# A change to a kernel

A Trainium2 kernel in raw Bass. Each change is traced through the code before it is run; then its result is given, and at the end why.

## The inputs

The reference program's inputs, by name, type and shape:

~~~text
L0_attn_a_x: float32 [4, 1024, 128]
L0_attn_a_Wq: float32 [128, 128]
L0_attn_a_Wk: float32 [128, 128]
L0_attn_a_Wv: float32 [128, 128]
L0_attn_a_Wo: float32 [128, 128]
L0_attn_b_Wq: float32 [128, 128]
L0_attn_b_bq: float32 [128]
L0_attn_b_Wk: float32 [128, 128]
L0_attn_b_bk: float32 [128]
L0_attn_b_Wv: float32 [128, 128]
L0_attn_b_bv: float32 [128]
L0_attn_b_Wa: float32 [16, 128]
L0_attn_b_ba: float32 [16]
L0_attn_b_Wb: float32 [16, 128]
L0_attn_b_bb: float32 [16]
L0_attn_b_conv_q: float32 [128, 1, 4]
L0_attn_b_conv_k: float32 [128, 1, 4]
L0_attn_b_conv_v: float32 [128, 1, 4]
L0_attn_b_Wo: float32 [128, 128]
L0_attn_b_bo: float32 [128]
L0_ffn_gate_w: float32 [128, 8]
L0_ffn_w1: float32 [8, 128, 256]
L0_ffn_w2: float32 [8, 256, 128]
L0_ffn_w3: float32 [8, 128, 256]
~~~

## The kernel

This version passes the check below. Parts that the changes do not touch are left out, as marked.

~~~python
from contextlib import ExitStack
import concourse.bass as bass
from concourse import mybir
F32 = mybir.dt.float32
BF16 = mybir.dt.bfloat16
ALU = mybir.AluOpType
ACT = mybir.ActivationFunctionType
AX = mybir.AxisListType
P = 128
H = 16
D = P // H
B = 4
S = 1024
N = B * S
NT = N // P
TB = S // P
CH = 512
NC_ = N // CH
CT = CH // P
LN_EPS = 1e-5
L2_EPS = 1e-6
NPART = 3
K1 = D + 1
R_ALL = NPART * NPART * K1
R_MAX = 96
R_END = R_MAX + NPART
GH = 4
NQ = H // GH
E, F = 8, 256
MF = F // P
VW = D + 1
class Count:
    def __init__(self, eng, sem, start=0):
        self.eng, self.sem, self.n = eng, sem, start
    def done(self, ins):
        ins.then_inc(self.sem, 1)
        self.n = self.n + 1
        self.eng.wait_ge(self.sem, self.n)
def wait_used(eng, sem, value):
    if not (isinstance(value, int) and value <= 0):
        eng.wait_ge(sem, value)
def repeat(eng, n, body):
    body(0)
    with eng.Fori(1, n) as i:
        body(i)
def chunk_pairs(eng, body):
    body(0, False)
    with eng.Fori(1, NC_ // 2 - 1) as i:
        body(i, False)
    body(NC_ // 2 - 1, True)
class Mem:
    def __init__(self, nc, ctx, phase):
        self.nc, self.ctx, self.phase, self.used = nc, ctx, phase, []
    def sb(self, name, shape, dt=F32):
        return self.ctx.enter_context(self.nc.sbuf_tensor(f"{self.phase}_{name}", shape, dt))
    def ps(self, name, shape, dt=F32):
        return self.ctx.enter_context(self.nc.psum_tensor(f"{self.phase}_{name}", shape, dt))
    def sem(self, name):
        s = self.ctx.enter_context(self.nc.semaphore(f"{self.phase}_{name}"))
        self.used.append(s)
        return s
    def sems(self, name, n):
        return [self.sem(f"{name}{i}") for i in range(n)]
    def block(self):
        self.ctx.callback(self.clear)
        return self.ctx.enter_context(self.nc.Block())
    def clear(self):
        numbers = sorted(s.num for s in self.used)
        with self.nc.Block() as block:
            @block.sync
            def _(sp):
                first = last = numbers[0]
                for n in numbers[1:] + [-1]:
                    if n == last + 1:
                        last = n
                        continue
                    sp.sem_clear(range(first, last + 1))
                    first = last = n
# ... lines 79 to 139 left out
        def _(pe):
            pe.wait_ge(s_id, 1)
            pe.wait_ge(s_w, 16 * 10)
            for i in range(8):
                mm = pe.transpose(turned_ps[i // 4][:, (i % 4) * P:(i % 4 + 1) * P], raw[:, i, :], g.ident[:, :])
            mm.then_inc(s_turned, 1)
            pe.transpose(gates_ps[:, 0:48], gates[:, :], g.ident[0:48, 0:48]).then_inc(s_turned, 1)
# ... lines 147 to 157 left out
                                         headmean[:, :, :].unsqueeze(3).to_broadcast([P, 2, H, D]), ALU.subtract))
            for b in range(B):
                dve.wait_ge(s_x[b], 16)
                for t in range(TB):
                    bn_stats_of(nc, g, b * TB + t)
            dve.tensor_scalar(g.wT[:, 0, :], g.wT[:, 0, :], 1.0 / D, None, ALU.mult)
def bn_stats_of(nc, g, tile):
    if isinstance(tile, int):
        return nc.vector.bn_stats(g.stats[:, tile, :], g.x[:, tile, :])
    one = bass.ds(tile, 1)
    return nc.vector.bn_stats(g.stats[:, one, :].rearrange("p o s -> p (o s)"),
                              g.x[:, one, :].rearrange("p o c -> p (o c)"))
def layer_norm_scales(nc, g, phase):
    with ExitStack() as ctx:
        m = Mem(nc, ctx, phase)
        msum = m.sb("msum", [P, NT])
        mdiff = m.sb("mdiff", [P, NT])
        m2 = m.sb("m2", [P, NT])
        var = m.sb("var", [P, NT])
        std = m.sb("std", [P, NT])
        eps = m.sb("eps", [P, 1])
        s_eps = m.sem("eps")
        s_chain = m.sem("chain")
        s_var = m.sem("var")
        s_std = m.sem("std")
        s_rstd = m.sem("rstd")
        block = m.block()
        @block.vector
        def _(dve):
            dve.memset(eps[:, :], LN_EPS).then_inc(s_eps, 1)
            chain = Count(dve, s_chain)
            stats = g.stats
            dve.tensor_tensor(msum[:, :], stats[:, :, 1], stats[:, :, 4], ALU.add)
            chain.done(dve.tensor_tensor(mdiff[:, :], stats[:, :, 1], stats[:, :, 4], ALU.subtract))
            dve.tensor_tensor(m2[:, :], stats[:, :, 2], stats[:, :, 5], ALU.add)
            chain.done(dve.scalar_tensor_tensor(out=var[:, :], in0=mdiff[:, :], scalar=0.25 * P,
                                                in1=mdiff[:, :], op0=ALU.mult, op1=ALU.mult))
            dve.tensor_tensor(var[:, :], var[:, :], m2[:, :], ALU.add).then_inc(s_var, 1)
            dve.wait_ge(s_std, 1)
            dve.reciprocal(g.rstd[:, :], std[:, :]).then_inc(s_rstd, 1)
            dve.wait_ge(s_rstd, 1)
            dve.scalar_tensor_tensor(out=g.nmr[:, :], in0=msum[:, :], scalar=-0.5, in1=g.rstd[:, :],
                                     op0=ALU.mult, op1=ALU.mult)
        @block.scalar
        def _(act):
            act.wait_ge(s_eps, 1)
            act.wait_ge(s_var, 1)
            act.activation(std[:, :], var[:, :], ACT.Sqrt, bias=eps[:, :], scale=1.0 / P).then_inc(s_std, 1)
def project_qkv(nc, g, scr):
    with ExitStack() as ctx:
        m = Mem(nc, ctx, "qkv")
        xn = m.sb("xn", [P, 2, CT, P])
        xnT = m.sb("xnT", [P, 2, CH])
        parts = [m.sb(f"parts_{w}", [P, 2, NPART, CH], BF16) for w in "qk"]
        square = [m.sb(f"square_{w}", [P, 2, CH]) for w in "qk"]
        rest = [m.sb(f"rest_{w}", [P, 2, CH]) for w in "qk"]
        vparts = m.sb("vparts", [48, 2, NPART, CH], BF16)
        vrest = m.sb("vrest", [48, 2, CH])
        ps_x = m.ps("ps_x", [P, CH])
        ps_qk = [[m.ps(f"ps_{w}{p}", [P, CH]) for p in range(2)] for w in "qk"]
        ps_v = m.ps("ps_v", [P, CH])
        ps_var = m.ps("ps_var", [P, CH])
        s_xn = m.sems("xn", 2)
        s_turn = m.sems("turned", 2)
        s_xnT = m.sems("xnT", 2)
        s_proj = [m.sems(f"proj_{w}", 2) for w in "qk"]
        s_v = m.sems("v", 2)
        s_vout = m.sems("v_out", 2)
        s_sq = [m.sems(f"square_{w}", 2) for w in "qk"]
        s_p1 = [m.sems(f"part1_{w}", 2) for w in "qk"]
        s_r = [m.sems(f"rest_{w}", 2) for w in "qk"]
        s_p2 = [m.sems(f"part2_{w}", 2) for w in "qk"]
        s_p3 = [m.sems(f"part3_{w}", 2) for w in "qk"]
        s_var = m.sems("var", 2)
        s_v1 = m.sems("vpart1_", 2)
        s_vr = m.sems("vrest", 2)
        s_v2 = m.sems("vpart2_", 2)
        s_v3 = m.sems("vpart3_", 2)
        s_out = m.sems("stored", 2)
        s_ones = m.sem("ones")
        NDMA = 4
        block = m.block()
        @block.gpsimd
        def _(pool):
            pool.memset(g.v1[:, :, :, D:VW], 1.0).then_inc(s_ones, 1)
            n = 1
            for op in (*g.q_op, *g.k_op):
                pool.wait_ge(s_ones, n)
                pool.memset(op[64:P, :, :].bitcast(mybir.dt.uint32), 0).then_inc(s_ones, 1)
                n += 1
            for op in g.k_op:
                pool.wait_ge(s_ones, n)
                pool.memset(op[R_MAX:R_END, :, :], 1.0).then_inc(s_ones, 1)
                n += 1
        @block.scalar
        def _(act):
            def normalise(i, p):
                wait_used(act, s_turn[p], i)
                for t in range(CT):
                    tile = (2 * i + p) * CT + t
                    ins = act.activation(xn[:, p, t, :], g.x[:, bass.ds(tile, 1), :], ACT.Identity,
                                         bias=g.nmr[:, bass.ds(tile, 1)], scale=g.rstd[:, bass.ds(tile, 1)])
                ins.then_inc(s_xn[p], 1)
            normalise(0, 0)
            def body(i, last):
                for p in range(2):
                    if not (last and p == 1):
                        normalise(i + p, 1 - p)
                    wait_used(act, s_out[p], 16 * NDMA * i)
                    for w in range(2):
                        act.wait_ge(s_proj[w][p], i + 1)
                        wait_used(act, s_var[p], i)
                        act.activation(square[w][:, p, :], ps_qk[w][p][:, :], ACT.Square).then_inc(s_sq[w][p], 1)
                        act.activation(parts[w][:, p, 0, :], ps_qk[w][p][:, :], ACT.Copy).then_inc(s_p1[w][p], 1)
                    for w in range(2):
                        act.wait_ge(s_r[w][p], i + 1)
                        act.activation(parts[w][:, p, 1, :], rest[w][:, p, :], ACT.Copy).then_inc(s_p2[w][p], 1)
                    act.wait_ge(s_var[p], i + 1)
                    act.activation(vparts[:, p, 0, :], ps_var[0:48, :], ACT.Copy).then_inc(s_v1[p], 1)
                    act.wait_ge(s_vr[p], i + 1)
                    act.activation(vparts[:, p, 1, :], vrest[:, p, :], ACT.Copy).then_inc(s_v2[p], 1)
            chunk_pairs(act, body)
        @block.tensor
        def _(pe):
            def turn(i, p):
                pe.wait_ge(s_xn[p], i + 1)
                wait_used(pe, s_xnT[1 - p], i + p)
                for t in range(CT):
                    mm = pe.transpose(ps_x[:, t * P:(t + 1) * P], xn[:, p, t, :], g.ident[:, :])
                mm.then_inc(s_turn[p], 1)
            turn(0, 0)
            def body(i, last):
                for p in range(2):
                    pe.wait_ge(s_xnT[p], i + 1)
                    for w in range(2):
                        wait_used(pe, s_r[w][p], i)
                        pe.matmul(ps_qk[w][p][:, :], g.wT[:, w, :], xnT[:, p, :], start=True,
                                  stop=True).then_inc(s_proj[w][p], 1)
                    wait_used(pe, s_vout[1 - p], i + p)
                    for t in range(CT):
                        mm = pe.matmul(ps_v[:, t * P:(t + 1) * P], xnT[:, p, t * P:(t + 1) * P], g.wT[:, 2, :],
                                       start=True, stop=True)
                    mm.then_inc(s_v[p], 1)
                    if not (last and p == 1):
                        turn(i + p, 1 - p)
                    wait_used(pe, s_vr[1 - p], i + p)
                    for w in range(2):
                        pe.wait_ge(s_sq[w][p], i + 1)
                        mm = pe.matmul(ps_var[0:48, :], g.varsel[:, w, :], square[w][:, p, :],
                                       start=(w == 0), stop=(w == 1))
                    mm.then_inc(s_var[p], 1)
            chunk_pairs(pe, body)
        @block.vector
        def _(dve):
            def take_turned(i, p):
                dve.wait_ge(s_turn[p], i + 1)
                wait_used(dve, s_v[p], i)
                dve.tensor_copy(xnT[:, p, :], ps_x[:, :]).then_inc(s_xnT[p], 1)
            dve.wait_ge(s_ones, 1)
            take_turned(0, 0)
            def body(i, last):
                for p in range(2):
                    for w in range(2):
                        dve.wait_ge(s_p1[w][p], i + 1)
                        dve.tensor_tensor(rest[w][:, p, :], ps_qk[w][p][:, :], parts[w][:, p, 0, :],
                                          ALU.subtract).then_inc(s_r[w][p], 1)
                    if not (last and p == 1):
                        take_turned(i + p, 1 - p)
                    dve.wait_ge(s_v[p], i + 1)
                    for t in range(CT):
                        ins = dve.tensor_copy(g.v1[:, bass.ds((2 * i + p) * CT + t, 1), :, 0:D],
                                              ps_v[:, t * P:(t + 1) * P].rearrange("p (h d) -> p h d", h=H))
                    ins.then_inc(s_vout[p], 1)
                    for w in range(2):
                        dve.wait_ge(s_p2[w][p], i + 1)
                        dve.tensor_tensor(parts[w][:, p, 2, :], rest[w][:, p, :], parts[w][:, p, 1, :],
                                          ALU.subtract).then_inc(s_p3[w][p], 1)
                    dve.wait_ge(s_v1[p], i + 1)
                    dve.tensor_tensor(vrest[:, p, :], ps_var[0:48, :], vparts[:, p, 0, :],
                                      ALU.subtract).then_inc(s_vr[p], 1)
                    dve.wait_ge(s_v2[p], i + 1)
                    dve.tensor_tensor(vparts[:, p, 2, :], vrest[:, p, :], vparts[:, p, 1, :],
                                      ALU.subtract).then_inc(s_v3[p], 1)
            chunk_pairs(dve, body)
        @block.sync
        def _(sp):
            def body(i):
                for p in range(2):
                    at = (2 * i + p) * CH
                    for w in range(2):
                        sp.wait_ge(s_p3[w][p], i + 1)
                        sp.dma_start(scr.terms[w][:, 0:D, :, bass.ds(at, CH)].rearrange("i d h t -> (d h) i t"),
                                     parts[w][:, p, :, :]).then_inc(s_out[p], 16)
                    sp.wait_ge(s_v3[p], i + 1)
                    for w in range(2):
                        sp.dma_start(scr.terms[w][:, D, :, bass.ds(at, CH)].rearrange("i h t -> h i t"),
                                     vparts[32 * w:32 * w + H, p, :, :]).then_inc(s_out[p], 16)
            repeat(sp, NC_ // 2, body)
            for p in range(2):
                sp.wait_ge(s_out[p], 16 * NDMA * (NC_ // 2))
LEAD = 8
PV_LAG = 3
COPY_AT = 2 * PV_LAG + 1
SPLIT = 6
PROBS = 16
STEPS = GH * TB
def attend(nc, g, scr):
    with ExitStack() as ctx:
        m = Mem(nc, ctx, "att")
        q_op, k_op = g.q_op, g.k_op
        probs = m.sb("probs", [P, PROBS, CH])
        vq = m.sb("vq", [P, 2, TB, 64])
        negmax = m.sb("negmax", [P, 2, STEPS])
        nm_rows = m.sb("nm_rows", [STEPS, P])
        nm_rest = m.sb("nm_rest", [STEPS, P])
        nm_parts = m.sb("nm_parts", [STEPS, 2, NPART, P], BF16)
        acc_sb = m.sb("acc_sb", [P, 2, CH])
        rsum = m.sb("rsum", [P, 2, CT, GH])
        ps_max = m.ps("ps_max", [P, 2, S])
        ps_prob = m.ps("ps_prob", [P, 2, CH])
        ps_acc = m.ps("ps_acc", [P, CH])
        ps_misc = m.ps("ps_misc", [P, CH])
        comb = ps_misc[:, P:P + CT * GH * VW].rearrange("p (t g r) -> p t g r", t=CT, g=GH)
        s_clear = m.sem("cleared")
        s_load = m.sems("loaded", NQ)
        s_scored = m.sem("scored")
        s_maxed = m.sem("maxed")
        s_nmT = m.sem("negmax_turned")
        s_nmch = m.sem("negmax_chain")
        s_nmp = m.sem("negmax_parts")
        s_nmrow = m.sem("negmax_rows")
        s_prob = m.sem("prob_scored")
        s_exp = m.sem("exped")
        s_vq = m.sem("v_staged")
        s_pv = m.sem("pv")
        s_acc = m.sem("acc_copied")
        s_comb = m.sem("combined")
        s_rsum = m.sem("rsum")
        s_misc = m.sem("misc_read")
        last_b = B - 1
        def batches(eng, body):
            body(0, True, False)
            with eng.Fori(1, last_b) as b:
                body(b, False, False)
            body(last_b, False, True)
        def prev(b, s):
            return (b, s - 1) if s else (b - 1, NQ - 1)
        def nxt(b, s, k):
            return (b, s + k) if s + k < NQ else (b + 1, s + k - NQ)
        block = m.block()
        @block.gpsimd
        def _(pool):
            pool.memset(vq[:, :, :, :], 0.0).then_inc(s_clear, 1)
            pool.wait_ge(s_clear, 1)
            def body(b, first, last):
                for s in range(NQ):
                    if not (first and s == 0):
                        pool.wait_ge(s_vq, NQ * b + s)
                    if not (first and s < 2):
                        pool.wait_ge(s_pv, 4 * TB * (NQ * b + s - 1))
                    pool.tensor_copy(vq[:, s % 2, :, 0:GH * VW],
                                     g.v1[:, bass.ds(b * TB, TB), s * GH:(s + 1) * GH, :].rearrange(
                                         "p t g r -> p t (g r)")).then_inc(s_vq, 1)
            batches(pool, body)
        @block.sync
        def _(sp):
            def load(b, s):
                heads = slice(s * GH, (s + 1) * GH)
                tok = bass.ds(b * S, S)
                for i in range(NPART):
                    row = i * NPART * K1
                    sp.dma_start(k_op[s][row:row + NPART * K1, :, :],
                                 scr.terms[1][:, :, heads, tok].rearrange("j d h t -> (j d) h t")
                                 ).then_inc(s_load[s], 16)
                    for j in range(NPART):
                        sp.dma_start(q_op[s][row + j * K1:row + (j + 1) * K1, :, :],
                                     scr.terms[0][i, :, heads, tok]).then_inc(s_load[s], 16)
            def max_rows(u, s):
                sp.wait_ge(s_nmp, u + 1)
                for i in range(NPART):
                    sp.dma_start(q_op[s][R_MAX + i:R_MAX + i + 1, :, :].rearrange("o g t -> o (g t)"),
                                 nm_parts[:, s % 2, i, :]).then_inc(s_nmrow, 16)
            for s in range(NQ):
                load(0, s)
            max_rows(0, 0)
            def body(b, first, last):
                for s in range(NQ):
                    if not (last and s == NQ - 1):
                        max_rows(NQ * b + s + 1, (s + 1) % NQ)
                    if not last:
                        sp.wait_ge(s_prob, 2 * STEPS * (NQ * b + s + 1))
                        load(b + 1, s)
            batches(sp, body)
        LOADS = 16 * (NPART + NPART * NPART)
        @block.tensor
        def _(pe):
            def scores_for_max(b, s, a, k):
                u = NQ * b + s
                if k == 0:
                    if a == 0:
                        pe.wait_ge(s_load[s], LOADS * (b + 1))
                    if not (isinstance(b, int) and b == 0 and s == 0 and a < 2):
                        pe.wait_ge(s_maxed, STEPS * u + a - 1)
                h, qt = a // TB, a % TB
                mm = pe.matmul(ps_max[:, a % 2, k * CH:(k + 1) * CH], q_op[s][0:R_ALL, h, qt * P:(qt + 1) * P],
                               k_op[s][0:R_ALL, h, k * CH:(k + 1) * CH], start=True, stop=True)
                if k == 1:
                    mm.then_inc(s_scored, 1)
            def scores_for_prob(b, s, j):
                u = NQ * b + s
                half, kt, h = j // STEPS, j % STEPS // GH, j % GH
                if j == 0:
                    pe.wait_ge(s_nmrow, 16 * NPART * (u + 1))
                if not (isinstance(b, int) and b == 0 and s == 0 and j < 2):
                    pe.wait_ge(s_exp, 2 * STEPS * u + j - 1)
                pe.matmul(ps_prob[:, j % 2, :], k_op[s][0:R_END, h, kt * P:(kt + 1) * P],
                          q_op[s][0:R_END, h, half * CH:(half + 1) * CH], start=True,
                          stop=True).then_inc(s_prob, 1)
            def pv(b, s, v, part):
                u = NQ * b + s
                half, kt = v // TB, v % TB
                cols = slice(part * CH // 2, (part + 1) * CH // 2)
                if part == 0:
                    pe.wait_ge(s_exp, 2 * STEPS * u + GH * (v + 1))
                    if v == 0:
                        pe.wait_ge(s_vq, u + 1)
                    if kt == 0 and not (isinstance(b, int) and b == 0 and s == 0 and half == 0):
                        pe.wait_ge(s_acc, 2 * u + half)
                for h in range(GH):
                    mm = pe.matmul(ps_acc[32 * h:32 * h + 32, cols], vq[:, s % 2, kt, VW * h:VW * h + 32],
                                   probs[:, (GH * v + h) % PROBS, cols], start=(kt == 0 and part == 0),
                                   stop=(kt == TB - 1 and part == 1))
                mm.then_inc(s_pv, 1)
            def combine(b, s, half, last=False):
                u = NQ * b + s
                pe.wait_ge(s_acc, 2 * u + half + 1)
                pe.wait_ge(s_misc, 3 * u + 1 + 2 * half - last)
                for t in range(CT):
                    mm = pe.matmul(comb[:, t], acc_sb[:, half, t * P:(t + 1) * P],
                                   g.ident[:, :].rearrange("p (g r) -> p g r", g=GH)[:, :, 0:VW],
                                   start=True, stop=True)
                mm.then_inc(s_comb, 1)
            def turn_max(b, s):
                u = NQ * b + s
                pe.wait_ge(s_maxed, STEPS * (u + 1))
                if not (isinstance(b, int) and b == 0 and s == 0):
                    pe.wait_ge(s_misc, 3 * u - 1)
                pe.transpose(ps_misc[0:STEPS, 0:P], negmax[:, s % 2, :], g.ident[:, :]).then_inc(s_nmT, 1)
            for a in range(STEPS):
                for k in range(2):
                    scores_for_max(0, 0, a, k)
            turn_max(0, 0)
            for a in range(LEAD):
                for k in range(2):
                    scores_for_max(0, 1, a, k)
            def body(b, first, last):
                for s in range(NQ):
                    for i in range(STEPS):
                        a = i + LEAD
                        k, a = (1, a) if a < STEPS else (2, a - STEPS)
                        for half in range(2):
                            if not (last and s + k >= NQ):
                                scores_for_max(*nxt(b, s, k), a, half)
                            scores_for_prob(b, s, 2 * i + half)
                        w = i - PV_LAG
                        for w in (w - 1, w) if w % (2 * TB) == 1 else () if w % (2 * TB) == 0 else (w,):
                            if w >= 0:
                                pv(b, s, w // 2, w % 2)
                            elif not (first and s == 0):
                                pv(*prev(b, s), (w + STEPS) // 2, w % 2)
                        if i == PV_LAG + 1 and not (first and s == 0):
                            combine(*prev(b, s), 1)
                        if i == STEPS // 2 + PV_LAG + 1:
                            combine(b, s, 0)
                        if i == STEPS - LEAD and not (last and s == NQ - 1):
                            turn_max(*nxt(b, s, 1))
            batches(pe, body)
            for w in range(STEPS - PV_LAG, STEPS):
                pv(last_b, NQ - 1, w // 2, w % 2)
            combine(last_b, NQ - 1, 1, last=True)
        @block.scalar
        def _(act):
            def copy_acc(b, s, half, part):
                u = NQ * b + s
                if part == 0:
                    act.wait_ge(s_pv, 4 * TB * u + 2 * TB * (half + 1))
                    if not (isinstance(b, int) and b == 0 and s == 0):
                        act.wait_ge(s_comb, 2 * u + half - 1)
                cols = slice(part * CH // 2, (part + 1) * CH // 2)
                ins = act.activation(acc_sb[:, half, cols], ps_acc[:, cols], ACT.Copy)
                if part == 1:
                    ins.then_inc(s_acc, 1)
            def body(b, first, last):
                for s in range(NQ):
                    u = NQ * b + s
                    for j in range(2 * STEPS):
                        if COPY_AT <= j <= COPY_AT + 1 and not (first and s == 0):
                            copy_acc(*prev(b, s), 1, j - COPY_AT)
                        if STEPS + COPY_AT <= j <= STEPS + COPY_AT + 1:
                            copy_acc(b, s, 0, j - STEPS - COPY_AT)
                        act.wait_ge(s_prob, 2 * STEPS * u + j + 1)
                        if j % GH == 0 and not (first and s == 0 and j < PROBS):
                            act.wait_ge(s_pv, 4 * TB * u + 2 * ((j - PROBS) // GH + 1))
                        act.activation(probs[:, j % PROBS, :], ps_prob[:, j % 2, :], ACT.Exp).then_inc(s_exp, 1)
            batches(act, body)
            for part in range(2):
                copy_acc(last_b, NQ - 1, 1, part)
        @block.vector
        def _(dve):
            def reduce_max(b, s, a):
                u = NQ * b + s
                dve.wait_ge(s_scored, STEPS * u + a + 1)
                if a == 0 and not (isinstance(b, int) and b == 0 and s < 2):
                    dve.wait_ge(s_nmT, u - 1)
                dve.tensor_reduce(negmax[:, s % 2, a:a + 1], ps_max[:, a % 2, :], AX.X, ALU.max,
                                  negate=True).then_inc(s_maxed, 1)
            def split_max(b, s, k):
                u = NQ * b + s
                rows, rest, parts = nm_rows[:, :], nm_rest[:, :], nm_parts[:, s % 2]
                if k == 0:
                    dve.wait_ge(s_nmT, u + 1)
                    if not (isinstance(b, int) and b == 0 and s < 2):
                        dve.wait_ge(s_nmrow, 16 * NPART * (u - 1))
                    dve.tensor_copy(rows, ps_misc[0:STEPS, 0:P]).then_inc(s_misc, 1)
                elif k == 1:
                    dve.wait_ge(s_misc, 1 if isinstance(u, int) and u == 0 else 3 * u)
                    dve.tensor_copy(parts[:, 0, :], rows).then_inc(s_nmch, 1)
                elif k < SPLIT:
                    dve.wait_ge(s_nmch, 4 * u + k - 1)
                    if k == 2:
                        dve.tensor_tensor(rest, rows, parts[:, 0, :], ALU.subtract).then_inc(s_nmch, 1)
                    elif k == 3:
                        dve.tensor_copy(parts[:, 1, :], rest).then_inc(s_nmch, 1)
                    elif k == 4:
                        dve.tensor_tensor(rows, rest, parts[:, 1, :], ALU.subtract).then_inc(s_nmch, 1)
                    else:
                        dve.tensor_copy(parts[:, 2, :], rows).then_inc(s_nmp, 1)
            def normalise(b, s, half):
                u = NQ * b + s
                dve.wait_ge(s_comb, 2 * u + half + 1)
                dve.reciprocal(rsum[:, half, :, :], comb[:, :, :, D]).then_inc(s_rsum, 1)
                dve.wait_ge(s_rsum, 2 * u + half + 1)
                for t in range(CT):
                    tile = b * TB + half * CT + t
                    out = g.o[:, bass.ds(tile, 1), s * GH * D:(s + 1) * GH * D].rearrange(
                        "p o (g d) -> p (o g) d", g=GH)
                    ins = dve.tensor_tensor(out, comb[:, t, :, 0:D],
                                            rsum[:, half, t, :].unsqueeze(2).to_broadcast([P, GH, D]), ALU.mult)
                ins.then_inc(s_misc, 1)
            for a in range(STEPS):
                reduce_max(0, 0, a)
            for k in range(SPLIT):
                split_max(0, 0, k)
            for a in range(LEAD):
                reduce_max(0, 1, a)
            def body(b, first, last):
                for s in range(NQ):
                    for i in range(STEPS):
                        a = i + LEAD
                        k, a = (1, a) if a < STEPS else (2, a - STEPS)
                        if not (last and s + k >= NQ):
                            reduce_max(*nxt(b, s, k), a)
                        if i == PV_LAG + 3 and not (first and s == 0):
                            normalise(*prev(b, s), 1)
                        if i == STEPS // 2 + PV_LAG + 3:
                            normalise(b, s, 0)
                        if 0 <= i - (STEPS - LEAD + 1) < SPLIT and not (last and s == NQ - 1):
                            split_max(*nxt(b, s, 1), i - (STEPS - LEAD + 1))
            batches(dve, body)
            normalise(last_b, NQ - 1, 1)
def project_out_a(nc, g):
    with ExitStack() as ctx:
        m = Mem(nc, ctx, "oproj")
        stage = m.sb("stage", [P, 2, CT, P])
        oT = m.sb("oT", [P, 2, CH])
        ps_t = [m.ps(f"ps_t{p}", [P, CH]) for p in range(2)]
        ps_y = [m.ps(f"ps_y{p}", [P, CH]) for p in range(2)]
        s_st = m.sems("staged", 2)
        s_turn = m.sems("turned", 2)
        s_oT = m.sems("oT", 2)
        s_y = m.sems("y", 2)
        s_add = m.sems("added", 2)
        block = m.block()
        @block.scalar
        def _(act):
            def body(i):
                for p in range(2):
                    wait_used(act, s_turn[p], i)
                    act.activation(stage[:, p, :, :], g.o[:, bass.ds((2 * i + p) * CT, CT), :],
                                   ACT.Copy).then_inc(s_st[p], 1)
            repeat(act, NC_ // 2, body)
        @block.tensor
        def _(pe):
            def body(i):
                for p in range(2):
                    pe.wait_ge(s_st[p], i + 1)
                    wait_used(pe, s_oT[p], i)
                    for t in range(CT):
                        mm = pe.transpose(ps_t[p][:, t * P:(t + 1) * P], stage[:, p, t, :], g.ident[:, :])
                    mm.then_inc(s_turn[p], 1)
                    pe.wait_ge(s_oT[p], i + 1)
                    wait_used(pe, s_add[p], i)
                    for t in range(CT):
                        mm = pe.matmul(ps_y[p][:, t * P:(t + 1) * P], oT[:, p, t * P:(t + 1) * P],
                                       g.wT[:, 3, :], start=True, stop=True)
                    mm.then_inc(s_y[p], 1)
            repeat(pe, NC_ // 2, body)
        @block.vector
        def _(dve):
            def body(i):
                for p in range(2):
                    dve.wait_ge(s_turn[p], i + 1)
                    wait_used(dve, s_y[p], i)
                    dve.tensor_copy(oT[:, p, :], ps_t[p][:, :]).then_inc(s_oT[p], 1)
                for p in range(2):
                    dve.wait_ge(s_y[p], i + 1)
                    xc = g.x[:, bass.ds((2 * i + p) * CT, CT), :]
                    dve.tensor_tensor(xc, xc, ps_y[p][:, :].rearrange("p (t c) -> p t c", t=CT),
                                      ALU.add).then_inc(s_add[p], 1)
                    dve.wait_ge(s_add[p], i + 1)
                    for t in range(CT):
                        bn_stats_of(nc, g, (2 * i + p) * CT + t)
            repeat(dve, NC_ // 2, body)
def moe(nc, g, ins, phase, norm_next):
    with ExitStack() as ctx:
        m = Mem(nc, ctx, phase)
        w1, w3, w2 = g.w1, g.w3, g.w2
        gate = m.sb("gate", [P, MF, CH])
        hT = m.sb("hT", [P, 2, MF, CH])
        ps_1 = [m.ps(f"ps_1{i}", [P, CH]) for i in range(MF)]
        ps_3 = [m.ps(f"ps_3{i}", [P, CH]) for i in range(MF)]
        ps_y = [m.ps(f"ps_y{i}", [P, CT, P]) for i in range(2)]
        xn = m.sb("xn", [P, CT, P])
        xnc = m.sb("xnc", [P, CH])
        xnT = m.sb("xnT", [P, N])
        logits = m.sb("logits", [P, CT, E])
        route = m.sb("route", [P, NT, E])
        rank = m.sb("rank", [P, E])
        best = m.sb("best", [P, 2, CT])
        at = m.sb("at", [P, CT, E])
        index = m.sb("index", [P, 2, CT])
        hot = [m.sb(f"hot{i}", [P, CT, E]) for i in range(2)]
        left = m.sb("left", [P, CT, E])
        gap = m.sb("gap", [P, 2, CT])
        weight = m.sb("weight", [P, 2, CT])
        ps_t = m.ps("ps_t", [P, CH])
        ps_l = m.ps("ps_l", [P, CT, E])
        s_xn = m.sem("xn")
        s_turn = m.sem("turned")
        s_xnc = m.sem("xnc")
        s_copy = m.sem("xnT")
        s_log = m.sem("logits")
        s_lout = m.sem("logits_out")
        s_rank = m.sem("rank")
        s_chain = m.sem("route_chain")
        s_gap = m.sem("gap")
        s_weight = m.sem("weight")
        wide = lambda a: a.unsqueeze(2).to_broadcast([P, CT, E])
        ROUTE = 14
        s_1 = m.sem("h1")
        s_3 = m.sem("h3")
        s_silu = m.sem("silu")
        s_h = m.sem("h")
        s_y = m.sem("y")
        s_add = m.sem("added")
        block = m.block()
        def chunks(eng, body):
            body(0, False)
            with eng.Fori(1, NC_ - 1) as c:
                body(c, False)
            body(NC_ - 1, True)
        @block.gpsimd
        def _(pool):
            pool.iota(rank[:, :], pattern=[[-1, E]], base=E, channel_multiplier=0,
                      allow_small_or_imprecise_dtypes=True).then_inc(s_rank, 1)
        @block.tensor
        def _(pe):
            def turn(c):
                pe.wait_ge(s_xn, c + 1)
                wait_used(pe, s_xnc, c)
                for t in range(CT):
                    mm = pe.transpose(ps_t[:, t * P:(t + 1) * P], xn[:, t, :], g.ident[:, :])
                mm.then_inc(s_turn, 1)
            def router(c):
                pe.wait_ge(s_xnc, c + 1)
                wait_used(pe, s_lout, c)
                for t in range(CT):
                    mm = pe.matmul(ps_l[:, t, :], xnc[:, t * P:(t + 1) * P], g.gate_w[:, :], start=True, stop=True)
                mm.then_inc(s_log, 1)
            def hidden(c, e):
                k = c * E + e
                if e == 0:
                    pe.wait_ge(s_copy, c + 1)
                for i in range(MF):
                    for w, ps, s, read in ((w1, ps_1, s_1, s_silu), (w3, ps_3, s_3, s_h)):
                        wait_used(pe, read, MF * (k - 1) + i + 1)
                        pe.matmul(ps[i][:, :], w[:, e, i * P:(i + 1) * P], xnT[:, bass.ds(c * CH, CH)],
                                  start=True, stop=True).then_inc(s, 1)
            def down(c, e):
                k = c * E + e
                wait_used(pe, s_add, k - 1)
                pe.wait_ge(s_h, MF * (k + 1))
                for t in range(CT):
                    for i in range(MF):
                        mm = pe.matmul(ps_y[e % 2][:, t, :], hT[:, e % 2, i, t * P:(t + 1) * P],
                                       w2[:, e, i, :], start=(i == 0), stop=(i == MF - 1))
                mm.then_inc(s_y, 1)
            turn(0)
            router(0)
            pe.wait_ge(g.s_experts, 16 * 3 * E)
            def body(c, last):
                for e in range(E):
                    hidden(c, e)
                    if e:
                        down(c, e - 1)
                    elif not (isinstance(c, int) and c == 0):
                        down(c - 1, E - 1)
                    if e == 1 and not last:
                        turn(c + 1)
                    if e == 3 and not last:
                        router(c + 1)
            chunks(pe, body)
            down(NC_ - 1, E - 1)
        @block.scalar
        def _(act):
            def normalise(c):
                wait_used(act, s_turn, c)
                for t in range(CT):
                    tile = c * CT + t
                    ins = act.activation(xn[:, t, :], g.x[:, bass.ds(tile, 1), :], ACT.Identity,
                                         bias=g.nmr[:, bass.ds(tile, 1)], scale=g.rstd[:, bass.ds(tile, 1)])
                ins.then_inc(s_xn, 1)
            def copy(c):
                act.wait_ge(s_xnc, c + 1)
                act.activation(xnT[:, bass.ds(c * CH, CH)], xnc[:, :], ACT.Copy).then_inc(s_copy, 1)
            def weigh(c):
                act.wait_ge(s_gap, 2 * (c + 1))
                act.activation(weight[:, :, :], gap[:, :, :], ACT.Sigmoid).then_inc(s_weight, 1)
            normalise(0)
            copy(0)
            weigh(0)
            def body(c, last):
                for e in range(E):
                    for i in range(MF):
                        n = MF * (c * E + e) + i
                        act.wait_ge(s_1, n + 1)
                        wait_used(act, s_h, n - MF + 1)
                        act.activation(gate[:, i, :], ps_1[i][:, :], ACT.Silu).then_inc(s_silu, 1)
                    if e == 0 and not last:
                        normalise(c + 1)
                    if e == 3 and not last:
                        copy(c + 1)
                    if e == 5 and not last:
                        weigh(c + 1)
            chunks(act, body)
        @block.vector
        def _(dve):
            ranks = rank[:, :].unsqueeze(1).to_broadcast([P, CT, E])
            def take_turned(c):
                dve.wait_ge(s_turn, c + 1)
                wait_used(dve, s_copy, c)
                wait_used(dve, s_log, c)
                dve.tensor_copy(xnc[:, :], ps_t[:, :]).then_inc(s_xnc, 1)
            def find_best(c, i):
                src = (logits, left)[i]
                chain = Count(dve, s_chain, ROUTE * c + 6 * i)
                if i == 0:
                    dve.wait_ge(s_log, c + 1)
# ... lines 826 to 838 left out
            def write_route(c):
                chain = Count(dve, s_chain, ROUTE * c + 11)
                dve.wait_ge(s_weight, c + 1)
                for i in range(2):
                    chain.done(dve.tensor_tensor(hot[i][:, :, :], hot[i][:, :, :], wide(weight[:, i, :]), ALU.mult))
                chain.done(dve.tensor_tensor(route[:, bass.ds(c * CT, CT), :], hot[0][:, :, :], hot[1][:, :, :],
                                             ALU.add))
            def product(c, e):
                k = c * E + e
                wait_used(dve, s_y, k - 1)
                for i in range(MF):
                    n = MF * k + i
                    dve.wait_ge(s_silu, n + 1)
                    dve.wait_ge(s_3, n + 1)
                    dve.tensor_tensor(hT[:, e % 2, i, :], gate[:, i, :], ps_3[i][:, :], ALU.mult).then_inc(s_h, 1)
            def add(c, e):
                k = c * E + e
                dve.wait_ge(s_y, k + 1)
                wait_used(dve, s_add, k)
                for t in range(CT):
                    xt = g.x[:, bass.ds(c * CT + t, 1), :].rearrange("p o c -> p (o c)")
                    ins = dve.scalar_tensor_tensor(
                        out=xt, in0=ps_y[e % 2][:, t, :],
                        scalar=route[:, bass.ds(c * CT + t, 1), e:e + 1].rearrange("p o c -> p (o c)"),
                        in1=xt, op0=ALU.mult, op1=ALU.add)
                ins.then_inc(s_add, 1)
            def stats_of_chunk(c):
                dve.wait_ge(s_add, E * (c + 1))
                for t in range(CT):
                    bn_stats_of(nc, g, c * CT + t)
# ... lines 869 to 894 left out
def moe_layer(nc, g, ins, phase, norm_next):
    layer_norm_scales(nc, g, phase + "_ln")
    moe(nc, g, ins, phase + "_moe", norm_next)
K = 4
LEFT = K // 2
def project_conv(nc, g, scr, sumsq):
    with ExitStack() as ctx:
        m = Mem(nc, ctx, "conv")
        HB = S // CH
        UNITS = 3 * HB
# ... lines 905 to 932 left out
        def batches(eng, body):
            body(0, False)
            with eng.Fori(1, B - 1) as b:
                body(b, False)
            body(B - 1, True)
        @block.gpsimd
        def _(pool):
            pool.memset(u[:, :, 0:LEFT], 0.0).then_inc(s_pad, 1)
            pool.wait_ge(s_pad, 1)
            pool.memset(u[:, :, LEFT + S:], 0.0).then_inc(s_pad, 1)
        @block.tensor
        def _(pe):
            def turn(b):
                for i in range(HB):
                    pe.wait_ge(s_xn[i], b + 1)
                    wait_used(pe, s_xnT, HB * (b - 1) + i + 1)
                    for t in range(CT):
                        mm = pe.transpose(ps_x[i][:, t * P:(t + 1) * P], xn[:, i, t, :], g.ident[:, :])
                    mm.then_inc(s_turn[i], 1)
            def project(b):
                pe.wait_ge(s_xnT, HB * (b + 1))
                for j in range(UNITS):
                    wait_used(pe, s_got, UNITS * b + j - 2)
                    pe.matmul(ps[j % 3][:, :], g.wT[:, 4 + j // HB, :], xnT[:, j % HB, :],
                              start=True, stop=True).then_inc(s_mm, 1)
            def gates(b):
                for i in range(HB):
                    wait_used(pe, s_ab, HB * (b - 1) + i + 1)
                    pe.matmul(ps_g[i][:, :], g.gatesT[:, :], xnT[:, i, :], start=True, stop=True
                              ).then_inc(s_gmm, 1)
            def sums(b):
                wait_used(pe, s_ss, b)
                for w in range(2):
                    pe.wait_ge(s_sq[w], b + 1)
                    for t in range(TB):
                        mm = pe.matmul(ps_s[:, w, t:t + 1], sq[:, w, t * P:(t + 1) * P], g.ones[:, 0:1],
                                       start=True, stop=True)
                mm.then_inc(s_sum, 1)
            turn(0)
            project(0)
            def body(b, last):
                gates(b)
                if not last:
                    turn(b + 1)
                    project(b + 1)
                sums(b)
# ... lines 979 to 981 left out
            def normalise(b):
                for i in range(HB):
                    wait_used(act, s_turn[i], b)
                    for t in range(CT):
                        tile = b * TB + i * CT + t
                        ins = act.activation(xn[:, i, t, :], g.x[:, bass.ds(tile, 1), :], ACT.Identity,
                                             bias=g.nmr[:, bass.ds(tile, 1)], scale=g.rstd[:, bass.ds(tile, 1)])
                    ins.then_inc(s_xn[i], 1)
            def first_silu(b, w):
                wait_used(act, s_y[w], b)
                for i in range(HB):
                    j = HB * w + i
                    act.wait_ge(s_mm, UNITS * b + j + 1)
                    act.activation(u[:, w, LEFT + i * CH:LEFT + (i + 1) * CH], ps[j % 3][:, :],
                                   ACT.Silu, bias=g.bias_qkv[:, w:w + 1]).then_inc(s_got, 1)
            def gates(b):
                wait_used(act, s_about, 32 * b)
                for i in range(HB):
                    act.wait_ge(s_gmm, HB * b + i + 1)
                    act.activation(ab[:, i, :], ps_g[i][:, :], ACT.Identity, bias=g.bias_ab[:, :]).then_inc(s_ab, 1)
            def second_silu(b, w):
                act.wait_ge(s_y[w], b + 1)
                wait_used(act, s_out[w], 16 * b)
                act.activation(z[:, w, :], y[:, w, :], ACT.Silu).then_inc(s_z[w], 1)
                if w < 2:
                    act.wait_ge(s_z[w], b + 1)
                    wait_used(act, s_sum, b)
                    act.activation(sq[:, w, :], z[:, w, :], ACT.Square).then_inc(s_sq[w], 1)
# ... lines 1010 to 1028 left out
            def take_turned(b):
                for i in range(HB):
                    dve.wait_ge(s_turn[i], b + 1)
                    wait_used(dve, s_gmm, HB * b)
                    dve.tensor_copy(xnT[:, i, :], ps_x[i][:, :]).then_inc(s_xnT, 1)
# ... lines 1034 to 1045 left out
            def take_sums(b):
                dve.wait_ge(s_sum, b + 1)
                dve.tensor_copy(sumsq[:, :, bass.ds(b * TB, TB)], ps_s[:, :, :]).then_inc(s_ss, 1)
            take_turned(0)
            def body(b, last):
                convolve(b, 0)
                convolve(b, 1)
                if not last:
                    take_turned(b + 1)
                if not (isinstance(b, int) and b == 0):
                    take_sums(b - 1)
                convolve(b, 2)
# ... lines 1058 to 1061 left out
            def store_gates(b):
                sp.wait_ge(s_ab, HB * (b + 1))
                for i in range(2):
                    sp.dma_start(scr.ab[i][:, bass.ds(b * S, S)],
                                 ab[32 * i:32 * i + H, :, :].rearrange("h i t -> h (i t)")).then_inc(s_about, 16)
            def body(b, last):
                store_gates(b)
                for w in range(3):
                    sp.wait_ge(s_z[w], b + 1)
                    sp.dma_start(scr.qkv[w][:, bass.ds(b * S, S)], z[:, w, :]).then_inc(s_out[w], 16)
# ... lines 1072 to 1089 left out
        def _(act):
            act.activation(norm[:, :, :], sumsq[:, :, :], ACT.Sqrt).then_inc(s_norm, 1)
        @block.vector
        def _(dve):
            chain = Count(dve, s_chain)
            dve.wait_ge(s_norm, 1)
            chain.done(dve.tensor_scalar(norm[:, :, :], norm[:, :, :], L2_EPS, None, ALU.add))
            chain.done(dve.reciprocal(inv[:, :, :], norm[:, :, :]))
            dve.tensor_copy(q_scale[:, :], inv[:, 0, :])
            dve.wait_ge(s_turn, 1)
            dve.tensor_copy(rows[:, :], ps[0:NT, :]).then_inc(s_rows, 1)
        @block.tensor
        def _(pe):
            pe.wait_ge(s_chain, 2)
            pe.transpose(ps[0:NT, :], inv[:, 1, :], g.ident[:, :]).then_inc(s_turn, 1)
        @block.sync
        def _(sp):
            sp.wait_ge(s_rows, 1)
            sp.dma_start(scr.k_scale.rearrange("(t p) -> t p", p=P), rows[:, :]).then_inc(s_out, 16)
            sp.wait_ge(s_out, 16)
L = 8
TH = S // 2
LB = TH // L
R = D // 2
W = P
WB = W // L
NW = S // W
def solve_and_scan(nc, g, scr, q, k_chan, a_chan):
    with ExitStack() as ctx:
        m = Mem(nc, ctx, "solve")
        k = m.sb("k", [P, D, TH])
        X = m.sb("X", [P, 2 * D, TH])
# ... lines 1122 to 1125 left out
        M = M_and_windows[:, :].rearrange("p (t c i) -> p t c i", t=L, c=LB)
# ... lines 1127 to 1151 left out
        HALF = P // 2
        LOADS = 2 * 4
        STEP = 4
# ... lines 1155 to 1176 left out
            def store_u(w):
                p = w % 2
                for r in range(2):
                    sp.wait_ge(s_step[r], STEP * WB * (w + 1))
                for dh in range(2):
                    for b in range(B):
                        lane = slice(HALF * dh + H * b, HALF * dh + H * (b + 1))
                        tok = slice(b * S + w * W, b * S + (w + 1) * W)
                        sp.dma_start(scr.u[:, tok].rearrange("(h d) t -> h d t", h=H)[:, dh * R:(dh + 1) * R, :],
                                     xv[lane, p, :, :]).then_inc(s_uout[p], 16)
# ... lines 1187 to 1208 left out
        def _(pool):
            pool.memset(dec[:, :, :, :], 1.0).then_inc(s_one, 1)
            pool.wait_ge(s_one, 1)
            pool.memset(St[:, :, :], 0.0).then_inc(s_one, 1)
# ... lines 1213 to 1308 left out
            def add_x(p, n, c):
                wait_used(act, s_step[1], STEP * (n - 2) + 2)
                act.activation(p1[:, c % 2, :, :, D], xv[:, p, :, c * L:(c + 1) * L], ACT.Copy
                               ).then_inc(s_addend, 1)
# ... lines 1313 to 1344 left out
        def _(sp):
            for b in range(B):
                tok = slice(b * S, (b + 1) * S)
                sp.dma_start(u[:, tok], scr.u[:, tok]).then_inc(s_in[b], 16)
        @block.gpsimd
        def _(pool):
            pool.memset(same[:, :, :], 1.0).then_inc(s_same, 1)
            pool.wait_ge(s_same, 1)
            pool.affine_select(out=same[:, :, :], in_=same[:, :, :], compare_op=ALU.is_ge, fill=0.0, base=0,
                               pattern=[[-D, H], [0, D]], channel_multiplier=1).then_inc(s_same, 1)
            pool.wait_ge(s_same, 2)
            pool.affine_select(out=same[:, :, :], in_=same[:, :, :], compare_op=ALU.is_ge, fill=0.0, base=D - 1,
                               pattern=[[D, H], [0, D]], channel_multiplier=-1).then_inc(s_same, 1)
            pool.wait_ge(s_same, 3)
            pool.memset(gather[:, :, :, :], 0.0).then_inc(s_same, 1)
# ... lines 1360 to 1364 left out
            def spread_k(b, e):
                n = D * b + e
                wait_used(pe, s_kd, n - 1)
                for i in range(2):
                    mm = pe.matmul(ps_k[e % 2][:, i * CH:(i + 1) * CH], spread[:, e, :],
                                   k[:, bass.ds(b * S + i * CH, CH)], start=True, stop=True)
                mm.then_inc(s_k, 1)
            def sum_o(b, e):
                n = D * b + e
                pe.wait_ge(s_qS, n + 1)
                if e == 0:
                    wait_used(pe, s_oT, b)
                for i in range(2):
                    mm = pe.matmul(ps_o[:, i * CH:(i + 1) * CH], gather[:, e, :, :].rearrange("p h d -> p (h d)"),
                                   qS[:, e % 2, i * CH:(i + 1) * CH], start=(e == 0), stop=(e == D - 1))
                mm.then_inc(s_o, 1)
            def project(b):
                pe.wait_ge(s_oT, b + 1)
                wait_used(pe, s_add, b)
                for t in range(TB):
                    mm = pe.matmul(ps_y[t // CT][:, t % CT, :], oT[:, t * P:(t + 1) * P], g.wT[:, 7, :],
                                   start=True, stop=True)
                mm.then_inc(s_y, 1)
            def body(b):
                before = not (isinstance(b, int) and b == 0)
                for e in range(D):
                    spread_k(b, e)
                    if e >= 2:
                        sum_o(b, e - 2)
                    elif before:
                        sum_o(b - 1, D - 2 + e)
                    if e == 2 and before:
                        project(b - 1)
# ... lines 1398 to 1417 left out
            def spread_u(b, e):
                n = D * b + e
                dve.wait_ge(s_k, n + 1)
                dve.tensor_tensor(kd[:, e % 2, :], u[:, bass.ds(b * S, S)], ps_k[e % 2][:, :],
                                  ALU.mult).then_inc(s_kd, 1)
            def add(b):
                dve.wait_ge(s_y, b + 1)
                for t in range(TB):
                    xt = g.x[:, bass.ds(b * TB + t, 1), :].rearrange("p o c -> p (o c)")
                    ins = dve.scalar_tensor_tensor(out=xt, in0=ps_y[t // CT][:, t % CT, :],
                                                   scalar=q_scale[:, bass.ds(b * TB + t, 1)], in1=xt,
                                                   op0=ALU.mult, op1=ALU.add)
                ins.then_inc(s_add, 1)
                dve.wait_ge(s_add, b + 1)
                for t in range(TB):
                    bn_stats_of(nc, g, b * TB + t)
# ... lines 1434 to 1451 left out
        def _(act):
            def body(b):
                act.wait_ge(s_o, D * (b + 1))
                wait_used(act, s_y, b)
                for i in range(2):
                    ins = act.activation(oT[:, i * CH:(i + 1) * CH], ps_o[:, i * CH:(i + 1) * CH], ACT.Copy)
                ins.then_inc(s_oT, 1)
            repeat(act, B, body)
class Shared:
    pass
def store(nc, out, x, name):
    with nc.semaphore(name) as s_out, nc.Block() as block:
        @block.sync
        def _(sp):
            sp.dma_start(out.rearrange("b (t p) c -> p (b t) c", p=P), x[:, :, :]).then_inc(s_out, 16)
            sp.wait_ge(s_out, 16)
def build(nc, ins, out, stop=None):
    g, scr = Shared(), Shared()
    scr.terms = [nc.dram_tensor(f"terms_{w}", (NPART, K1, H, N), BF16, kind="Internal").ap() for w in "qk"]
    scr.qkv = [nc.dram_tensor(f"delta_{w}", (P, N), F32, kind="Internal").ap() for w in "qkv"]
    scr.ab = nc.dram_tensor("delta_ab", (2, H, N), F32, kind="Internal").ap()
    scr.k_scale = nc.dram_tensor("delta_k_scale", (N,), F32, kind="Internal").ap()
    scr.k = nc.dram_tensor("delta_k_normed", (P, N), F32, kind="Internal").ap()
    scr.u = nc.dram_tensor("delta_u", (P, N), F32, kind="Internal").ap()
# ... lines 1476 to 1531 left out
_INS = ["a_x", "a_Wq", "a_Wk", "a_Wv", "a_Wo", "b_Wq", "b_bq", "b_Wk", "b_bk", "b_Wv", "b_bv", "b_Wa", "b_ba",
        "b_Wb", "b_bb", "b_conv_q", "b_conv_k", "b_conv_v", "b_Wo", "b_bo", "f_gate_w", "f_w1", "f_w2", "f_w3"]
_LAYERS = {"a": "L0_attn_a_", "b": "L0_attn_b_", "f": "L0_ffn_"}
def kernel(**inputs):
# ... lines 1536 to 1540 left out
    for name in _INS:
        a = np.ascontiguousarray(inputs[_LAYERS[name[0]] + name[2:]])
        arrays[f"in_{name}"] = a
        ins[name] = nc.dram_tensor(f"in_{name}", a.shape, mybir.dt.from_np(a.dtype), kind="ExternalInput").ap()
    out = nc.dram_tensor("out_x", (B, S, P), F32, kind="ExternalOutput").ap()
# ... lines 1546 to 1549 left out
~~~

## The check

Each version is built for the chip and then run in the instruction-level simulator with its race detector on. The run must end, and the outputs must be finite and agree with the reference within bounds. A version can fail by a data race, a semaphore race, a deadlock, NaN or inf, wrong values, a read of memory that it has not written, or a refusal by the build. The simulator fills memory that was never written with NaN and refuses most reads of bytes that still belong to an earlier tile.

## Change 1, to the kernel above

~~~diff
--- before.py
+++ after.py
@@ -355,7 +355,7 @@
             repeat(sp, NC_ // 2, body)
             for p in range(2):
                 sp.wait_ge(s_out[p], 16 * NDMA * (NC_ // 2))
-LEAD = 8
+LEAD = 12
 PV_LAG = 3
 COPY_AT = 2 * PV_LAG + 1
 SPLIT = 6
~~~

### Trace

1. There is one hunk: `LEAD = 8` becomes `LEAD = 12`, used only in `attend`. It sets the prefill `for a in range(LEAD)` on PE and DVE, the mapping `a = i + LEAD`, the PE test `i == STEPS - LEAD` for `turn_max`, and the DVE window `0 <= i - (STEPS - LEAD + 1) < SPLIT` for `split_max`. It touches `ps_max`, `negmax`, `ps_misc`, `nm_rows`, and the semaphores `s_scored`, `s_maxed`, `s_nmT`, `s_misc`, `s_nmp`. No shape changes.

2. Numbers: STEPS = 4 * 8 = 32. `turn_max` moves from i = 24 to i = 20. `split_max` k = 0..5 moves from i = 25..30 to i = 21..26. These do not move: PE `combine(b, s, 0)` at 16 + 3 + 1 = 20, and DVE `normalise(b, s, 0)` at 16 + 3 + 3 = 22.

3. Prefill: PE issues unit 1 scores for a = 0..11, each waiting for `s_maxed` at 32 + a - 1. DVE runs `reduce_max(0, 1, a)` for a = 0..11, waiting for `s_scored` at 32 + a + 1. Both sides run 12 trips and alternate over two `ps_max` slots. The counts agree.

4. Does the new mapping skip or repeat a score? With i = 0..19, a = 12..31 of unit u+1; with i = 20..31, a = 0..11 of unit u+2. Together with the prefill, each unit gets 0..31 once. PE and DVE use the same formula, so this closes.

5. Is `negmax` overwritten too soon? At i = 20 DVE starts unit u+2 in the slot of unit u. It waits for `s_nmT` at (u+2) - 1 = u+1, which is the transpose of unit u, done one unit earlier. For u = 0, unit 2 waits for 1, supplied by the prologue `turn_max(0, 0)`. This closes by `dve.wait_ge(s_nmT, u - 1)`.

6. Are the operand loads early enough? Unit 4 scores begin while unit 2 runs. `load(1, 0)` follows `s_prob` >= 64, reached when unit 0 ends, and before it `max_rows` of unit 1 needs `s_nmp` >= 2. Nothing there needs unit 2, provided unit 1's split completes.

7. Does the order of increments on `s_misc` survive? Only `split_max` k = 0 and the last multiply of `normalise` increment it. In the old order unit 0 gives: prologue split 1, `normalise(0, 0, 0)` at i = 22 gives 2, and the split of unit 1 at i = 25 gives 3. The PE wait `pe.wait_ge(s_misc, 3 * u - 1)` in `turn_max` for unit 1 asks for 2, so it needs that normalise.

8. The new order on PE, first body, s = 0, i = 20: `combine(0, 0, 0)` waits for `s_acc` >= 1 and `s_misc` >= 3*0 + 1 = 1, which the prologue supplies, and it issues. `turn_max(0, 1)` follows: `s_maxed` >= 64 is met by a = 31 at i = 19. Then `s_misc` >= 2. The counter stands at 1, because the first unit skips the i = 6 normalise through `not (first and s == 0)`.

9. The new order on DVE: at i = 20 it reduces unit 2, a = 0, and at i = 21 it reduces a = 1. In that same step i - 21 = 0, so `split_max(0, 1, 0)` runs and issues `dve.wait_ge(s_nmT, u + 1)` = 2. `s_nmT` is 1; the second increment comes only from PE's `turn_max(0, 1)`. The `normalise(b, s, 0)` that would raise `s_misc` to 2 sits at i = 22, behind this wait on the in-order DVE stream.

10. Can DVE reach i = 21 at all? Its `s_scored` for unit 2, a = 1 is 64 + 2 = 66. PE issues scores a = 0 at i = 20 but a = 1 only at i = 21, after `turn_max`. So DVE may already stop in `reduce_max` at i = 21, one instruction earlier in the same cycle. Either way it never reaches i = 22, and PE never passes i = 20.

11. Can another engine free it? ACT and Pool never increment `s_misc` or `s_nmT`. ACT supplies `s_acc` for the combine, then runs out of `s_prob`. The wait is closed between PE and DVE on every schedule.

12. Is a race met first? Up to that point the `ps_misc` writes and reads are those of the prologue and one combine, ordered by `s_misc` >= 1. The `ps_max` slots keep their `s_maxed` and `s_scored` waits. No earlier fault appears. The forecast is a deadlock in the first unit of `attend`: PE at `s_misc` >= 2, with DVE held before the normalise that would provide it.

Verdict before the run: it deadlocks (chance of passing: 2 in 100).

### Result

The version deadlocked.

~~~text
DeadlockException: Deadlock detected!
simulate(): machine quiescent with 57 timeline(s) still parked — deadlock:
  core 0 I-1037: parked on SemWait { wait: SyncWait { sync_type: semaphore, id: 179, ant_name: Some("att_pv"), wait_mode: sem_ge_imm, wait_value: Some(32), wait_reg: None }, receive_overhead_ns: 35 }
  core 0 I-1171: parked on SemWait { wait: SyncWait { sync_type: semaphore, id: 174, ant_name: Some("att_negmax_parts"), wait_mode: sem_ge_imm, wait_value: Some(2), wait_reg: None }, receive_overhead_ns: 0 }
  core 0 I-1769: parked on SemWait { wait: SyncWait { sync_type: semaphore, id: 183, ant_name: Some("att_misc_read"), wait_mode: sem_ge_imm, wait_value: Some(2), wait_reg: None }, receive_overhead_ns: 29 }
~~~

## Trying a fix

Steps 8 to 11 found it: `att_misc_read` at 2 is PE's `turn_max`. `att_negmax_parts` at 2 is SP's `max_rows`; `att_pv` at 32 is Pool's third unit. The list is cut: three of 57. The turn must follow `normalise(b, s, 0)`, independent of `LEAD`, with the split behind it.

~~~diff
--- before.py
+++ after.py
@@ -362,4 +362,5 @@
 PROBS = 16
 STEPS = GH * TB
+TURN_AT = STEPS // 2 + PV_LAG + 5
 def attend(nc, g, scr):
     with ExitStack() as ctx:
@@ -530,5 +531,5 @@
                         if i == STEPS // 2 + PV_LAG + 1:
                             combine(b, s, 0)
-                        if i == STEPS - LEAD and not (last and s == NQ - 1):
+                        if i == TURN_AT and not (last and s == NQ - 1):
                             turn_max(*nxt(b, s, 1))
             batches(pe, body)
@@ -622,6 +623,6 @@
                         if i == STEPS // 2 + PV_LAG + 3:
                             normalise(b, s, 0)
-                        if 0 <= i - (STEPS - LEAD + 1) < SPLIT and not (last and s == NQ - 1):
-                            split_max(*nxt(b, s, 1), i - (STEPS - LEAD + 1))
+                        if 0 <= i - (TURN_AT + 1) < SPLIT and not (last and s == NQ - 1):
+                            split_max(*nxt(b, s, 1), i - (TURN_AT + 1))
             batches(dve, body)
             normalise(last_b, NQ - 1, 1)
~~~

`TURN_AT` is 24, so DVE reaches `normalise` at 22 with its scores already issued, and the split fills 25 to 30, restoring the `s_misc` order. `LEAD` stays 12. The new risk is that unit u+2 starts reducing at 20, before unit u+1 is turned; it uses the other `negmax` slot and waits only for unit u's transpose, already issued. Loads for the next batch come more than a unit earlier, so a hidden second fault seems unlikely. Chance of passing: 94 in 100.

The patched version passed the check.

The pass confirms that turning at 24 and splitting from 25 cures the fault with `LEAD` at 12; it was not run on a chip. The earlier turn at 20 is given up. "independent of `LEAD`" does not hold below 7: there the turn at 24 would wait for maxima whose scores PE issues only after it. With a lead of 7 the last score, a = 31, is issued at i = 24, before the turn in that same step. "waits only for unit u's transpose" leaves out `s_scored`.

## Why change 1 failed

The rule comes from the code: a wait needs an increment that is reachable without passing it. With `LEAD = 8` the turn stood at i = 32 - 8 = 24, behind the normalise at 22, so that increment was always reachable.

With the turn at 20, DVE stops at i = 21 in `reduce_max` for a = 1 of unit 2, which needs `s_scored` >= 66. PE issued only a = 0 of that unit, so the count stays at 65. The split wait is not reached.

A chip would hang too (not run), since the hang page of the Trainium skill names unsatisfiable semaphore waits as a cause.

The trace in hindsight. Steps 8 and 10 decided it: PE needs `s_misc` >= 2 at i = 20 while DVE's increment sits at i = 22. Step 9 is false in "at i = 21 it reduces a = 1. In that same step i - 21 = 0, so `split_max(0, 1, 0)` runs": DVE stops before the split. Step 10 supplies the number but says DVE "may already stop" there, where the stop is certain. The first result confirms steps 8 and 11 through the parked wait. The failing run did not reach the later units of steps 5 and 6; the patched version kept `LEAD` at 12, ran through them and passed. No step rested on left-out lines, and no second fault showed.

To carry over. When a lead constant moves one engine's wait earlier in a shared unrolled schedule, list every increment the wait counts and check that its engine can reach it. That includes the per-step scores which the blocked engine would have issued next.
